# A change to a kernel

A Trainium2 kernel in raw Bass. Each change is traced through the code before it is run; then its result is given, and at the end why.

## The inputs

From the reference program:

~~~python
kernel_name = 'mk_lm_tower_d1_tok_ids768_r4_8b66a6'
~~~

The reference program's inputs, by name, type and shape:

~~~text
x: int32 [4, 512]
L0_tok_emb: float32 [8000, 192]
L0_tok_norm_w: float32 [2, 192]
L0_tok_in_proj_w: float32 [2, 192, 768]
L0_tok_conv_w: float32 [2, 384, 1, 4]
L0_tok_conv_b: float32 [2, 384]
L0_tok_x_proj_w: float32 [2, 384, 44]
L0_tok_dt_proj_w: float32 [2, 12, 384]
L0_tok_dt_proj_b: float32 [2, 384]
L0_tok_A_log: float32 [2, 384, 16]
L0_tok_D: float32 [2, 384]
L0_tok_out_proj_w: float32 [2, 384, 192]
L0_attn_ln_w: float32 [192]
L0_attn_ln_b: float32 [192]
L0_attn_W_in: float32 [13104, 192]
L0_attn_W_dt: float32 [384, 48]
L0_attn_conv_w: float32 [384, 4]
L0_attn_conv_b: float32 [384]
L0_attn_A_log: float32 [384, 16]
L0_attn_Dskip: float32 [384]
L0_attn_dt_bias: float32 [384]
L0_attn_norm_w: float32 [384]
L0_attn_W_res: float32 [384, 192]
L0_attn_W_out: float32 [192, 384]
L0_ffn_w_in: float32 [1024, 192]
L0_ffn_g_in: float32 [192]
L0_ffn_w_out: float32 [192, 512]
L0_ffn_g_out: float32 [512]
~~~

## The kernel

This version passes the check below. Parts that the changes do not touch are left out, as marked.

~~~python
import numpy as np
def build_program(nc, t, out):
    from contextlib import ExitStack
    import concourse.bass as bass
    from concourse import mybir
    f32, bf16, f16 = mybir.dt.float32, mybir.dt.bfloat16, mybir.dt.float16
    i32 = mybir.dt.int32
    ALU, ACT, AX = mybir.AluOpType, mybir.ActivationFunctionType, mybir.AxisListType
    ds = bass.ds
    P = 128
    SEQS, T = t["x"].shape
    VOCAB, DM = t["L0_tok_emb"].shape
    LAYERS, DI, NS = t["L0_tok_A_log"].shape
    K = t["L0_attn_conv_w"].shape[1]
    R = t["L0_tok_dt_proj_w"].shape[1]
    RM = t["L0_attn_W_dt"].shape[1]
    HID = t["L0_ffn_w_out"].shape[1]
    NC = DI // P
# ... lines 19 to 21 left out
    MIX_TILES = 2 * NC + 2
    GROUPS = 2 * NC
    TILES = MIX_TILES + GROUPS * NS
# ... lines 25 to 27 left out
    with ctx:
        ctx.enter_context(nc.allow_non_contiguous_dma(reason="small parameters, one element per partition"))
        used = [0]
        def sb(name, shape, dt):
            n = int(np.prod(shape[1:])) * (4 if dt in (f32, i32) else 2)
            used[0] += (n + 31) // 32 * 32
            return ctx.enter_context(nc.sbuf_tensor(name, list(shape), dt))
        def sem(name):
            return ctx.enter_context(nc.semaphore(name))
        ps = ctx.enter_context(nc.psum_tensor("ps", [P, 8, 512], f32))
        C_BANK, XR_BANK, Z_BANK, DTP_BANK = (4, 7), (5, 6, 5), (6, 6, 6), (6, 5, 6)
        def bank(i, p0=0, p1=P, n=512):
            return ps[p0:p1, i, 0:n]
# ... lines 41 to 99 left out
        zs2 = sb("zs2", [P, 2, NC, T], f32)
        decay = sb("decay", [P, 2, NC, T], f32)
        dbu = sb("dbu", [P, 2, NC, T], f32)
        hs = sb("hs", [P, NC, T], f32)
        b_sb = sb("b_sb", [P, 3, T], f32)
        xr_pad = sb("xr_pad", [P, NC, K - 1 + T], f32)
        xc = sb("xc", [P, NC, T], f32)
# ... lines 107 to 115 left out
        A_mix = sb("A_mix", [P, NC, NS], f32)
        cw_mix = sb("cw_mix", [P, NC, K], f32)
        cb_mix = sb("cb_mix", [P, NC], f32)
        D_mix = sb("D_mix", [P, NC], f32)
        dtb_mix = sb("dtb_mix", [P, NC], f32)
        nw_mix = sb("nw_mix", [P, NC], f32)
        lnp = sb("lnp", [P, 2, 2], f32)
        lnr = sb("lnr", [P, 2, DM], f32)
        sm = sb("sm", [P, 8], f32)
        rmax = sb("rmax", [P, TILES], f32)
        rinv = sb("rinv", [P, 2, NS], f32)
        rraw = sb("rraw", [P, NS], f32)
        scratch = sb("scratch", [P, 64], f32)
        column = [-1]
        consts = sb("consts", [P, 4], f32)
        eps5, eps6, unround, toround = (consts[:, i:i + 1] for i in range(4))
        wcomb = sb("wcomb", [HK, 2, DM], f32)
        wdtT = sb("wdtT", [RM, DI], f32)
        woutT = sb("woutT", [P, NC, DM], f32)
        f_w1T = sb("f_w1T", [HK, 2, 2 * HID], bf16)
        f_w2T = sb("f_w2T", [P, HID // P, DM], bf16)
        f_w = sb("f_w", [P, 8], f32)
        f_bn = sb("f_bn", [P, TT, 6], f32)
        f_ag = sb("f_ag", [P, TT, 2], f32)
        f_mv = sb("f_mv", [P, SEQS * TT, 2], f32)
        f_rows = zs2[:, :, :, :].rearrange("p a c t -> p (a c t)")
        f_w1 = f_rows[:, 0:2 * HID // P * DM].rearrange("p (a k) -> p a k", k=DM)
        f_w2 = f_rows[0:HK, 2 * HID // P * DM:2 * HID // P * DM + 2 * HID].rearrange("p (a n) -> p a n", n=HID)
        f_junk = sp_e[:, :, :].rearrange("p c t -> p (c t)")
        stages = [buf[:, :, :, :].rearrange("p a c t -> p (a c t)")[:, 0:NS * DM].rearrange("p (n k) -> p n k", n=NS) for buf in (decay, xdt2)]
        scaled_a = dbu[:, :, :, :].rearrange("p a c t -> p (a c t)")[:, 0:NS * P].rearrange("p (n k) -> p n k", n=NS)
        scaled_b = delta2[:, :, :, :].rearrange("p a c t -> p (a c t)")[:, 0:NS * P].rearrange("p (n k) -> p n k", n=NS)
        delta_m, xdt_m, zs_m, y_m = delta2[:, 0], xdt2[:, 0], zs2[:, 0], zs2[:, 1]
        b_m = delta2[:, 1]
        splits = xdt2[:, 1].rearrange("p c t -> p (c t)").bitcast(f16).rearrange("p (a t) -> p a t", t=T)
        xh0, xl0, xh1, xl1 = splits[:, 0, :], splits[:, 1, :], splits[:, 2, :], splits[0:DM - P, 3, :]
        hlnT = sp_e
        dthT = sp_e[0:RM, 2, :]
# ... lines 154 to 159 stand in the diff
        def decay_slot(n):
            return decay[:, SLOT[n]] if SLOT[n] < 2 else decay_third
        def dbu_slot(n):
            return dbu[:, SLOT[n]] if SLOT[n] < 2 else dbu_third
        def wait_slot(eng, it, n):
            if not isinstance(it, int) or NS * it + n >= 3:
                eng.wait_ge(scan_done, NS * it + n - AGO[n] + 1)
        def w_steps(q):
            return range(2, 4) if isinstance(q, int) and q == 0 else range(4)
        def w_tiles(q, k, n=4):
            first = 4 * (k - 2) if isinstance(q, int) and q == 0 else q * NS - (NS - 2 * 4) + 4 * k
            return slice(first, first + n) if isinstance(first, int) else ds(first, n)
        def w_before(q, k):
            return 8 * q - 4 + 2 * k
        def w_groups(eng, body):
            body(0, 0)
            body(1, 1)
            with eng.Fori(0, GROUPS // 2 - 1) as i:
                body(2 * i + 2, 0)
                body(2 * i + 3, 1)
            body(GROUPS, 0)
        assert used[0] <= 208 * 1024 - 1024, used[0]
        S = {}
        def s(name):
            if name not in S:
                S[name] = sem(name)
            return S[name]
        scan_done = s("scan_done")
        par_loaded, ids_loaded, first_gathered, gathered = s("par_loaded"), s("ids_loaded"), s("first_gathered"), s("gathered")
        N_PAR, N_MIX_PAR = 6 * LAYERS, 6 + 8
        block = ctx.enter_context(nc.Block())
        @block.sync
        def _(sp):
            def load(dst, src, name="par_loaded"):
                sp.dma_start(dst, src).then_inc(s(name), 16)
# ... lines 195 to 219 left out
            load(A_mix[:, :, :], t["L0_attn_A_log"].rearrange("(c p) n -> p c n", p=P), "mix_par_loaded")
            load(cw_mix[:, :, :], t["L0_attn_conv_w"].rearrange("(c p) k -> p c k", p=P), "mix_par_loaded")
            for dst, name in ((cb_mix, "conv_b"), (D_mix, "Dskip"), (dtb_mix, "dt_bias"), (nw_mix, "norm_w")):
# ... lines 223 to 259 left out
        def _(pool):
# ... lines 261 to 281 left out
            def softplus_sum(nx):
                pool.wait_ge(s("sp_logs"), nx + 1)
                g.tensor_tensor(sp_r, sp_l, sp_r, ALU.add).then_inc(s("sp_summed"), 1)
# ... lines 285 to 301 left out
            def gate(it, par):
# ... lines 303 to 306 left out
                g.tensor_tensor(xc[:, :, :], xc[:, :, :], zs2[:, ds(par, 1), :, :].rearrange("p a c t -> p (a c) t"), ALU.mult).then_inc(s("gated"), 1)
# ... lines 308 to 311 left out
                    unit(it, n)
                    if n == NS - 3:
                        softplus_sum(it + 1)
                xdt_product(it + 1, (it + 1) & 1)
                for n in range(4):
                    unit(it + 1, n)
                    if n == 2:
                        gate(it, it & 1)
            for n in range(4, NS):
                unit(ITS - 1, n)
            gate(ITS - 1, (ITS - 1) & 1)
            pool.wait_ge(s("h_added"), ITS + 2)
            def scale_group(q, odd):
                pool.wait_ge(s("w_rowmax"), q + 1)
                for k in w_steps(q):
                    if not isinstance(q, int) or w_before(q - 1, k) >= 0:
                        pool.wait_ge(s("w_turned"), w_before(q - 1, k) + 2)
                    r = 4 * (k - w_steps(q)[0])
                    rows, put = slice(r, r + 4), slice(4 * k, 4 * k + 4)
                    inv = rinv[:, odd, rows].rearrange("p (n o) -> p n o", o=1)
                    g.tensor_tensor(scaled_a[:, put, :], stages[odd][:, rows, 0:P], inv.to_broadcast([P, 4, P]), ALU.mult)
                    for k0 in (0, DM - P):
                        last = g.tensor_tensor(scaled_b[:, put, k0:k0 + DM - P], stages[odd][:, rows, P:DM], inv.to_broadcast([P, 4, DM - P]), ALU.mult)
                    last.then_inc(s("w_scaled"), 2)
            w_groups(pool, scale_group)
            with pool.Fori(0, SEQS) as b:
                tap = xdt_m[:, 0, :]
                c = NC - 1
                pool.wait_ge(s("m_u_copied"), NC * (b + 1))
                held()
                g.tensor_scalar(xc[:, c, :], xr_pad[:, c, K - 1:], cw_mix[:, c, K - 1:K], cb_mix[:, c:c + 1], ALU.mult, ALU.add)
                for k in range(K - 2, -1, -1):
                    pool.drain()
                    g.tensor_tensor(tap, xr_pad[:, c, k:k + T], cw_mix[:, c, k:k + 1].to_broadcast([P, T]), ALU.mult)
                    pool.drain()
# ... lines 347 to 364 stand in the diff
                for j in range(TT):
                    pool.wait_ge(s("f_y_ready"), TT * b + j + 1)
                    held()
                    g.tensor_tensor(tile_of(f_yg, b, j), f_y[:, j, :], f_g2, ALU.mult).then_inc(s("f_yg_ready"), 1)
        @block.scalar
        def _(act):
            A = nc.scalar.activation
            def held():
                column[0] += 1
                A(scratch[:, column[0]:column[0] + 1], consts[:, 0:1], ACT.Copy)
            xn = tokbuf
            def scale_tokens(nx, b):
                for j in range(TT):
                    A(xn[:, j, 0:DM], h[:, ds(b * TT + j, 1), :].rearrange("p a k -> p (a k)"), ACT.Square, accum_out=stat[:, j:j + 1])
                act.drain()
                A(stat[:, 4:8], stat[:, 0:4], ACT.Ln, bias=eps5, scale=1.0 / DM)
                act.drain()
                A(stat[:, 8:12], stat[:, 4:8], ACT.Exp, scale=-0.5)
                act.drain()
                for j in range(TT):
                    last = A(xn[:, j, 0:DM], h[:, ds(b * TT + j, 1), :].rearrange("p a k -> p (a k)"), ACT.Copy, scale=stat[:, 8 + j:9 + j])
                last.then_inc(s("xn_scaled"), 1)
            def copy_turned(nx, lay):
                act.wait_ge(s("xn_turned"), nx + 1)
                held()
                for a in range(2):
                    last = A(xnT[:, a, :], bank(5 + a, 0, HK), ACT.Copy, scale=nw_tok[:, ds(lay, 1), a])
                last.then_inc(s("xnT_ready"), 1)
            def copy_conv_input(nx, lay, c):
                act.wait_ge(s("xr_done"), NC * nx + c + 1)
                held()
                A(xr_pad[:, c, K - 1:], bank(XR_BANK[c]), ACT.Copy)
                A(xc[:, c, :], bank(XR_BANK[c]), ACT.Identity, scale=cw_tok[:, ds(lay, 1), c, K - 1], bias=cb_tok[:, ds(lay, 1), c]).then_inc(s("xr_copied"), 1)
            def copy_gate(nx, par, c):
                act.wait_ge(s("z_done"), NC * nx + c + 1)
                held()
                A(zs2[:, ds(par, 1), c, :].rearrange("p a t -> p (a t)"), bank(Z_BANK[c]), ACT.Copy).then_inc(s("z_copied"), 1)
            def silu_u(nx, par):
                act.wait_ge(s("conv_done"), nx + 1)
                held()
                A(u2[:, ds(par, 1), :].rearrange("p a t -> p (a t)"), xc[:, :, :].rearrange("p c t -> p (c t)"), ACT.Silu).then_inc(s("u_ready"), 1)
# ... lines 406 to 408 left out
            def copy_projected(nx, par):
                act.wait_ge(s("bc_done"), nx + 1)
                held()
                A(pieces[:, ds(par, 1), :].rearrange("p a t -> p (a t)"), bank(5), ACT.Copy).then_inc(s("pieces_high"), 1)
                A(dtT, bank(5, 0, R), ACT.Copy).then_inc(s("dt_copied"), 1)
            def softplus_parts(nx, lay, chunks):
# ... lines 415 to 423 left out
                A(sp_e[:, :, :], sp_e[:, :, :], ACT.Exp, scale=-1.0)
                act.drain()
                A(sp_l, sp_e[:, :, :], ACT.Ln, bias=1.0).then_inc(s("sp_logs"), 1)
            def unit(it, par, lay, n):
# ... lines 428 to 431 left out
                A(b_sb[:, SLOT[n], :], bank(3), ACT.Copy).then_inc(s("b_copied"), 1)
                for c in range(NC):
                    last = A(decay_slot(n)[:, c, 1:], delta2[:, ds(par, 1), c, 1:].rearrange("p a t -> p (a t)"), ACT.Exp,
                             scale=A_tok[:, ds(lay, 1), c, n])
# ... lines 436 to 442 left out
            A(A_tok[:, :, :, :], A_tok[:, :, :, :], ACT.Exp).then_inc(s("A_exp"), 1)
# ... lines 444 to 486 left out
                for n in range(4):
                    unit(nx, npar, nl, n)
            for n in range(4, NS):
                unit(ITS - 1, (ITS - 1) & 1, LAYERS - 1, n)
            silu_z((ITS - 1) & 1)
            act.wait_ge(s("A_mix_clamped"), 1)
            A(A_mix[:, :, :], A_mix[:, :, :], ACT.Exp).then_inc(s("A_mix_exp"), 1)
            act.wait_ge(s("h_added"), ITS + 2)
            def high_parts(q, odd):
                for k in w_steps(q):
                    for i, W in enumerate((WA, WC)):
                        act.wait_ge(s("w_turned"), w_before(q, k) + i + 1)
                        A(W[:, w_tiles(q, k), :].rearrange("p a o -> p (a o)"), bank(2 * k + i), ACT.Copy).then_inc(s("w_high"), 1)
            w_groups(act, high_parts)
            act.wait_ge(s("f_w_loaded"), 16 * 2)
            A(f_junk, f_w1.rearrange("p a k -> p (a k)"), ACT.Abs, accum_out=f_w[:, 0:1])
            A(xc[0:HK, 0:2, :], f_w2, ACT.Abs, accum_out=f_w[0:HK, 1:2]).then_inc(s("f_wsums"), 1)
            act.wait_ge(s("small_turned"), 1)
            A(woutT[:, :, :], ps[:, 2:5, 0:DM], ACT.Copy)
            A(wdtT[:, :], ps[0:RM, 5, 0:DI], ACT.Copy).then_inc(s("small_copied"), 1)
            act.wait_ge(s("m_combined"), 1)
            A(wcomb[:, :, :], bank(0, 0, HK, 2 * DM).rearrange("p (a k) -> p a k", a=2), ACT.Copy)
            for c in range(NC):
                last = A(woutT[:, c, :], woutT[:, c, :], ACT.Copy, scale=nw_mix[:, c:c + 1])
            last.then_inc(s("m_weights_ready"), 1)
            def m_roots(nb):
                act.wait_ge(s("m_stats1"), nb + 1)
                A(stat[:, 40:44], stat[:, 33:41:2], ACT.Sqrt, bias=eps5).then_inc(s("m_root1"), 1)
                act.wait_ge(s("m_stats2"), nb + 1)
                A(stat[:, 40:44], stat[:, 48:52], ACT.Sqrt, bias=eps5).then_inc(s("m_root2"), 1)
            def m_split(nb):
                act.wait_ge(s("m_turned"), nb + 1)
                for a in range(2):
                    A(xnf[:, a, :], bank(6 + a), ACT.Identity, scale=lnp[:, a, 0:1], bias=lnp[:, a, 1:2])
                act.drain()
                A(xh0, xnf[:, 0, :], ACT.Copy)
# ... lines 523 to 528 stand in the diff
            A(f_w2T[:, :, :], ps[:, 0:2, 0:2 * DM].rearrange("p a (b n) -> p a b n", b=2), ACT.Identity, bias=unround).then_inc(s("f_wT_ready"), 1)
            m_split(0)
            with act.Fori(0, SEQS) as b:
                exp_and_ln()
                act.wait_ge(s("m_dth_done"), b + 1)
                A(dthT, bank(2, 0, RM), ACT.Copy, scale=rmax[0:RM, 2 * NC:2 * NC + 1]).then_inc(s("m_dth_copied"), 1)
                for c in range(NC):
                    act.wait_ge(s("m_u_done"), NC * b + c + 1)
                    A(xr_pad[:, c, K - 1:], bank(M_U_BANK[c]), ACT.Copy, scale=rmax[:, NC + c:NC + c + 1]).then_inc(s("m_u_copied"), 1)
                for c in range(NC):
                    act.wait_ge(s("m_dtp_done"), NC * b + c + 1)
                    bias = dtb_mix[:, c:c + 1]
                    A(e_m[:, c, :], bank(M_DTP_BANK[c]), ACT.Abs, bias=bias)
                    A(r_m[:, c, :], bank(M_DTP_BANK[c]), ACT.Relu, bias=bias).then_inc(s("m_dtp_copied"), 1)
                act.drain()
                A(e_m, e_m, ACT.Exp, scale=-1.0).then_inc(s("m_exps"), 1)
                act.drain()
                A(l_m, e_m, ACT.Ln, bias=1.0).then_inc(s("m_logs"), 1)
# ... lines 547 to 572 stand in the diff
                act.drain()
                A(zs_m, zs_m, ACT.Silu).then_inc(s("m_zs_ready"), 1)
                m_split(b + 1)
                act.wait_ge(s("m_gated"), b + 1)
                A(sq_m, hs[:, :, :], ACT.Square).then_inc(s("m_squared"), 1)
                act.wait_ge(s("m_mean_done"), b + 1)
                A(stat[:, 52:56], bank(M_OUT_BANK + 1)[:, 2 * DM:2 * DM + TT], ACT.Sqrt, bias=eps6, scale=1.0 / DI).then_inc(s("m_root3"), 1)
            act.wait_ge(s("f_stats"), 1)
            A(f_root, f_mv[:, :, 1], ACT.Sqrt, bias=eps5).then_inc(s("f_root1"), 1)
            act.wait_ge(s("f_ms_ready"), 1)
            A(f_root, f_ms, ACT.Sqrt, bias=eps6).then_inc(s("f_root2"), 1)
            act.wait_ge(s("f_qs_ready"), 1)
            with act.Fori(0, SEQS) as b:
                for j in range(TT):
                    fx = f_x[:, ds(b * TT + j, 1), :].rearrange("p a k -> p (a k)")
                    last = A(fx, fx, ACT.Identity, scale=f_qs[:, ds(b * TT + j, 1)], bias=toround)
                last.then_inc(s("f_x_rounded"), 1)
            def silu_gate(b, j):
                act.wait_ge(s("f_up_done"), TT * b + j + 1)
                held()
                A(f_s[:, j, :], bank(2 * j + 1), ACT.Silu, scale=f_dq[:, ds(b * TT + j, 1)]).then_inc(s("f_silu"), 1)
            def square(b, j):
                act.wait_ge(s("f_y_ready"), TT * b + j + 1)
                held()
                A(f_s[:, j, :], f_y[:, j, :], ACT.Square, accum_out=f_ss[:, ds(b * TT + j, 1)])
            with act.Fori(0, SEQS) as b:
                nc.scalar.preload_act_table_set("silu_and_others")
                silu_gate(b, 0)
                for j in range(1, TT):
                    silu_gate(b, j)
                    square(b, j - 1)
                square(b, TT - 1)
                act.drain()
            A(f_root3, f_ss, ACT.Sqrt, bias=eps6, scale=1.0 / HID).then_inc(s("f_root3"), 1)
            act.wait_ge(s("f_qs2_ready"), 1)
            def quantise(b, j):
                tile = f_yg[:, ds(b * TT + j, 1), :].rearrange("p a k -> p (a k)")
                A(tile, tile, ACT.Identity, scale=f_qs2[:, ds(b * TT + j, 1)], bias=toround).then_inc(s("f_y_rounded"), 1)
# ... lines 611 to 614 left out
        def _(dve):
# ... lines 616 to 618 left out
            v.memset(decay[:, :, :, 0:1], 0.0)
# ... lines 620 to 629 left out
            v.tensor_tensor(idf[:, :], idf[:, :], neg[:, :], ALU.add)
# ... lines 631 to 641 left out
            def taps(chunks, cw, ks):
                for k in ks:
                    for c in chunks:
                        last = v.scalar_tensor_tensor(xc[:, c, :], xr_pad[:, c, k:k + T], cw(c, k), xc[:, c, :], ALU.mult, ALU.add)
# ... lines 646 to 663 left out
            def softplus_correction(nx, par):
                dve.wait_ge(s("sp_logs"), nx + 1)
                v.tensor_scalar(xc[:, :, :], sp_e[:, :, :], 1.0, -1.0, ALU.add, ALU.add)
                dve.drain()
                v.tensor_tensor(xc[:, :, :], sp_e[:, :, :], xc[:, :, :], ALU.subtract)
                dve.drain()
            def softplus_total(nx, par):
                dve.wait_ge(s("sp_summed"), nx + 1)
                v.tensor_tensor(flat(delta2, par), sp_r.rearrange("p c t -> p (c t)"), xc[:, :, :].rearrange("p c t -> p (c t)"), ALU.add).then_inc(s("delta_ready"), 1)
            def unit(it, n):
# ... lines 674 to 676 left out
                v.tensor_tensor_scan(hs[:, :, :].rearrange("p c t -> p (c t)"),
                                     decay_slot(n).rearrange("p c t -> p (c t)"),
                                     dbu_slot(n).rearrange("p c t -> p (c t)"), 0.0, ALU.mult, ALU.add).then_inc(scan_done, 1)
# ... lines 680 to 684 left out
                v.tensor_tensor(prod[:, n % 2], hs[:, :, :], ps[:, cb:cb + 1, :].to_broadcast([P, NC, T]), ALU.mult).then_inc(s("c_used"), 1)
            def complete_y(it, lay, par):
                dve.wait_ge(s("summed"), NS * (it + 1))
                uu = u2[:, ds(par, 1), :].rearrange("p a (c t) -> p (a c) t", c=NC)
                for c in range(NC):
                    last = v.scalar_tensor_tensor(xc[:, c, :], uu[:, c, :], D_tok[:, ds(lay, 1), c], bank(c), ALU.mult, ALU.add)
                last.then_inc(s("y_complete"), 1)
            def add_out(name, hb, projected, count, b0):
                dve.wait_ge(s(projected), count)
                hv = hb.rearrange("p (a j) k -> p a j k", a=2)
                v.tensor_tensor(hv, hv, ps[:, b0:b0 + 2, 0:2 * DM].rearrange("p a (j k) -> p a j k", j=2), ALU.add).then_inc(s(name), 1)
# ... lines 696 to 727 left out
            v.memset(rmax[:, :], 1.0)
            v.memset(stages[0][:, 2 * NC:MIX_TILES, :], 0.0)
# ... lines 730 to 732 left out
            v.tensor_scalar(A_mix[:, :, :], A_mix[:, :, :], 81.0, None, ALU.min).then_inc(s("A_mix_clamped"), 1)
# ... lines 734 to 738 left out
            v.tensor_tensor(sm[:, 3:4], sm[:, 2:3], sm[:, 1:2], ALU.add)
# ... lines 740 to 746 left out
            dve.wait_ge(s("A_mix_exp"), 1)
            v.tensor_scalar(A_mix[:, :, :], A_mix[:, :, :], -1.0, None, ALU.mult)
            def row_maxima(q, odd):
                n = 4 * len(w_steps(q))
                dve.drain()
                dve.wait_ge(s(("w_staged_even", "w_staged_odd")[odd]), 32 + 16 * (q // 2) if not odd else 16 * ((q + 1) // 2))
                v.tensor_reduce(rraw[:, 0:n], stages[odd][:, 0:n, :], AX.X, ALU.max, apply_absolute_value=True)
                dve.drain()
                v.tensor_scalar(rraw[:, 0:n], rraw[:, 0:n], TINY, None, ALU.max)
                dve.drain()
                v.tensor_scalar(rmax[:, w_tiles(q, w_steps(q)[0], n)], rraw[:, 0:n], sm[:, 4:5], None, ALU.mult)
                v.reciprocal(rinv[:, odd, 0:n], rraw[:, 0:n]).then_inc(s("w_rowmax"), 1)
            def low_parts(q):
                for k in w_steps(q):
                    done = w_before(q, k)
                    for i, (hi, lo, p0) in enumerate(((WA, WB, 0), (WC, WC, 64))):
                        dve.wait_ge(s("w_high"), done + i + 1)
                        hi_part, lo_part = (W[p0:P, w_tiles(q, k), :].rearrange("p a o -> p (a o)") for W in (hi, lo))
                        v.tensor_tensor(lo_part, bank(2 * k + i, p0, P), hi_part, ALU.subtract).then_inc(s("w_low"), 1)
            def scale_ahead(q, odd):
                if not (isinstance(q, int) and q == GROUPS):
                    row_maxima(q + 1, 1 - odd)
                low_parts(q)
            row_maxima(0, 0)
            w_groups(dve, scale_ahead)
            dve.wait_ge(s("f_wmean"), 1)
            for i, count in ((0, 2 * HID * DM), (1, HID * DM)):
                v.tensor_scalar(f_w[:, 2 + i:3 + i], ps[:, 7, i:i + 1], 1.0 / count, 1e-5, ALU.mult, ALU.max)
            dve.drain()
            v.reciprocal(f_w[:, 4:6], f_w[:, 2:4])
            dve.drain()
            weights = ((f_w1, 0, P), (f_w2, 1, HK))
            for w, i, n in weights:
                v.tensor_scalar(w, w, f_w[0:n, 4 + i:5 + i], 1.0, ALU.mult, ALU.min)
            dve.drain()
            for w, i, n in weights:
# ... lines 783 to 789 stand in the diff
                    return h[:, ds(b * TT + j, 1), :].rearrange("p a k -> p (a k)")
                variance = stat[:, 33:41:2]
                for j in range(TT):
                    v.bn_stats(stat[:, 6 * j:6 * j + 6], hj(j))
                dve.drain()
                for j in range(TT):
                    last = v.bn_aggr(stat[:, 32 + 2 * j:34 + 2 * j], stat[:, 6 * j:6 * j + 6])
                last.then_inc(s("m_stats1"), 1)
                dve.wait_ge(s("m_root1"), nb + 1)
                v.reciprocal(stat[:, 44:48], stat[:, 40:44])
                dve.drain()
                v.tensor_tensor(stat[:, 48:52], variance, stat[:, 44:48], ALU.mult)
                dve.drain()
                v.tensor_tensor(stat[:, 48:52], stat[:, 48:52], stat[:, 44:48], ALU.mult).then_inc(s("m_stats2"), 1)
                for j in range(TT):
                    v.tensor_scalar(hln[:, j, :], hj(j), stat[:, 32 + 2 * j:33 + 2 * j], stat[:, 44 + j:45 + j], ALU.subtract, ALU.mult)
                dve.drain()
                dve.wait_ge(s("m_root2"), nb + 1)
                v.reciprocal(stat[:, 40:44], stat[:, 40:44])
                dve.drain()
                for j in range(TT):
                    for d0, s0, w in ((0, 0, DM), (DM, P, DM - P)):
                        last = v.tensor_scalar(tokbuf[:, j, d0:d0 + w], hln[:, j, s0:s0 + w], stat[:, 40 + j:41 + j], None, ALU.mult)
                last.then_inc(s("m_xhat_ready"), 1)
            def low_halves(nb):
                dve.wait_ge(s("m_high"), nb + 1)
                v.tensor_tensor(xl0, xnf[:, 0, :], xh0, ALU.subtract)
                v.tensor_tensor(xl1, xnf[0:DM - P, 1, :], xh1[0:DM - P, :], ALU.subtract).then_inc(s("m_low"), 1)
            normalise(0, 0)
            low_halves(0)
            dve.drain().then_inc(s("m_h_added"), 1)
            with dve.Fori(0, SEQS) as b:
                dve.wait_ge(s("m_u_copied"), NC * b + NC - 1)
                for c in range(NC - 1):
                    v.tensor_scalar(xc[:, c, :], xr_pad[:, c, K - 1:], cw_mix[:, c, K - 1:K], cb_mix[:, c:c + 1], ALU.mult, ALU.add)
                dve.drain()
                taps(range(NC - 1), lambda c, k: cw_mix[:, c, k:k + 1], range(K - 2, -1, -1))
                dve.wait_ge(s("m_exps"), b + 1)
                v.tensor_scalar(delta_m, e_m, 1.0, -1.0, ALU.add, ALU.add)
                dve.drain()
                v.tensor_tensor(delta_m, e_m, delta_m, ALU.subtract)
                dve.drain()
                v.tensor_tensor(delta_m, r_m, delta_m, ALU.add)
                dve.drain()
                dve.wait_ge(s("m_logs"), b + 1)
                def add_log(c):
                    v.tensor_tensor(delta_m[:, c, :], l_m[:, c, :], delta_m[:, c, :], ALU.add)
                def clip_delta(c):
                    v.tensor_scalar(delta_m[:, c, :], delta_m[:, c, :], 0.0001, 1.0, ALU.max, ALU.min).then_inc(s("m_delta_ready"), 1)
                add_log(0)
                dve.drain()
                for c in range(1, NC):
                    clip_delta(c - 1)
                    add_log(c)
                    dve.drain()
                clip_delta(NC - 1)
                dve.wait_ge(s("m_res_done"), b + 1)
                hv = hseq(b).rearrange("p (a j) k -> p a j k", a=2)
# ... lines 848 to 870 stand in the diff
                low_halves(b + 1)
                dve.wait_ge(s("m_root3"), b + 1)
                v.reciprocal(stat[:, 56:60], stat[:, 52:56])
                dve.drain()
                dve.wait_ge(s("m_out_done"), b + 1)
                for j in range(TT):
                    hj = h[:, ds(b * TT + j, 1), :].rearrange("p a k -> p (a k)")
                    last = v.scalar_tensor_tensor(hj, ps[:, M_OUT_BANK + j // 2, (j % 2) * DM:(j % 2 + 1) * DM], stat[:, 56 + j:57 + j], hj, ALU.mult, ALU.add)
                last.then_inc(s("m_h_added"), 1)
                dve.drain()
                for j in range(TT):
                    v.bn_stats(f_bn[:, j, :], h[:, ds(b * TT + j, 1), :].rearrange("p a k -> p (a k)"))
                dve.drain()
                for j in range(TT):
                    v.bn_aggr(f_ag[:, j, :], f_bn[:, j, :])
                dve.drain()
                v.tensor_copy(f_mv[:, ds(b * TT, TT), :], f_ag[:, :, :])
                dve.drain()
            dve.drain().then_inc(s("f_stats"), 1)
            dve.wait_ge(s("f_root1"), 1)
            v.reciprocal(f_rstd, f_root)
            dve.drain()
            v.tensor_tensor(f_ms, f_mv[:, :, 1], f_rstd, ALU.mult)
            dve.drain()
            v.tensor_tensor(f_ms, f_ms, f_rstd, ALU.mult).then_inc(s("f_ms_ready"), 1)
            dve.wait_ge(s("f_loaded"), 16 * 2)
            with dve.Fori(0, SEQS) as b:
                for j in range(TT):
                    v.scalar_tensor_tensor(f_x[:, ds(b * TT + j, 1), :].rearrange("p a k -> p (a k)"), h[:, ds(b * TT + j, 1), :].rearrange("p a k -> p (a k)"),
                                           f_mv[:, ds(b * TT + j, 1), 0], f_g1, ALU.subtract, ALU.mult)
            dve.drain()
            v.tensor_reduce(f_am, f_x, AX.X, ALU.max, apply_absolute_value=True)
            dve.wait_ge(s("f_root2"), 1)
            v.reciprocal(f_rms, f_root)
            def quant_factors(fac, am, qs, dq, i):
                dve.drain()
                v.tensor_tensor(am, am, fac, ALU.mult)
# ... lines 908 to 923 left out
            def copy_xT(b):
                dve.wait_ge(s("f_turned"), b + 1)
                v.tensor_scalar(f_xT[:, :, b * T:(b + 1) * T], ps[0:HK, 2 * b:2 * b + 2, :], ROUND, None, ALU.subtract).then_inc(s("f_xT_ready"), 1)
# ... lines 927 to 954 left out
            def add_down(b, j):
                hj = h[:, ds(b * TT + j, 1), :].rearrange("p a k -> p (a k)")
                dve.wait_ge(s("f_down_done"), TT * b + j + 1)
                v.scalar_tensor_tensor(hj, bank(4 + j, n=DM), f_dq2[:, ds(b * TT + j, 1)], hj, ALU.mult, ALU.add)
# ... lines 959 to 976 left out
        def _(pe):
# ... lines 978 to 1042 left out
            def project_out(src, w, name, b0, tiles=range(TT)):
                for j in tiles:
                    for c in range(NC):
                        last = mm(ps[:, b0 + j // 2, (j % 2) * DM:(j % 2 + 1) * DM], src[:, c, j * P:(j + 1) * P], w[:, c, :], start=c == 0, stop=c == NC - 1)
# ... lines 1047 to 1063 left out
            with pe.Fori(0, ITS - 1) as it:
# ... lines 1065 to 1093 left out
                project_out(xc, out_w, "out_done", 5, (0, 1))
                unit(nx, npar, 2)
                project_out(xc, out_w, "out_done", 5, (2, 3))
# ... lines 1097 to 1102 left out
            project_out(xc, out_w, "out_done", 5)
# ... lines 1104 to 1117 left out
            mm(ps[:, 7, 0:2], ones[:, :], f_w[:, 0:2], start=True, stop=True).then_inc(s("f_wmean"), 1)
            wo = stages[1][0:HK, NC:NC + 4, :].rearrange("p a k -> p (a k)").rearrange("p (a n) -> p a n", a=2)
            for c in range(NC):
                for a in range(2):
                    tr(ps[:, 2 + c, a * HK:(a + 1) * HK], wo[:, a, c * P:(c + 1) * P], ident[0:HK, 0:HK])
            for c in range(NC):
                last = tr(ps[0:RM, 5, c * P:(c + 1) * P], stages[1][:, NC + 4, c * RM:(c + 1) * RM], ident[:, :])
# ... lines 1125 to 1132 left out
            for a in range(2):
                for r in range(2 * HID // P):
                    tr(ps[0:HK, 4 + 2 * a + r // 4, (r % 4) * P:(r % 4 + 1) * P], f_w1[:, r, a * HK:(a + 1) * HK], ident[:, :])
            for r in range(HID // P):
                for a in range(2):
                    last = tr(ps[:, r // 2, (r % 2) * DM + a * HK:(r % 2) * DM + (a + 1) * HK], f_w2[:, a, r * P:(r + 1) * P], ident[0:HK, 0:HK])
# ... lines 1139 to 1145 left out
                return mm(out_ap, WC[0:DM - P, tile, 0:m], xl1, start=False, stop=True)
            def turn_tokens(nb):
                pe.wait_ge(s("m_xhat_ready"), nb + 1)
                for a in range(2):
                    for j in range(TT):
                        last = tr(bank(6 + a)[:, j * P:(j + 1) * P], tokbuf[:, j, a * P:(a + 1) * P], ident[:, :])
                last.then_inc(s("m_turned"), 1)
                for a in range(2):
                    for j in range(TT):
                        last = tr(ps[0:HK, a, j * P:(j + 1) * P], hln[:, j, a * HK:(a + 1) * HK], ident[:, :])
                last.then_inc(s("m_hln_turned"), 1)
            turn_tokens(0)
            with pe.Fori(0, SEQS) as b:
                pe.wait_ge(s("m_low"), b + 1)
                wide(bank(2, 0, RM), 2 * NC, RM).then_inc(s("m_dth_done"), 1)
                pe.wait_ge(s("m_hlnT_ready"), b + 1)
                for c in range(NC):
                    wide(bank(M_U_BANK[c]), NC + c).then_inc(s("m_u_done"), 1)
                pe.wait_ge(s("m_dth_copied"), b + 1)
                for c in range(NC):
                    mm(bank(M_DTP_BANK[c]), wdtT[:, c * P:(c + 1) * P], dthT, start=True, stop=True).then_inc(s("m_dtp_done"), 1)
                pe.wait_ge(s("m_u_copied"), NC * (b + 1))
                for c in range(NC):
                    wide(bank(M_Z_BANK[c]), c).then_inc(s("m_z_done"), 1)
                pe.wait_ge(s("m_h_added"), b + 1)
                for j in range(TT):
                    for a in range(2):
                        last = mm(ps[:, M_OUT_BANK + j // 2, (j % 2) * DM:(j % 2 + 1) * DM], hlnT[0:HK, a, j * P:(j + 1) * P], wcomb[:, a, :], start=a == 0, stop=a == 1)
                last.then_inc(s("m_res_done"), 1)
                def b_rows(n):
                    for c in range(NC):
                        i = NC * (NS * b + n) + c
                        if n >= 1:
                            pe.wait_ge(s("m_b_copied"), i - NC + 1)
                        wide(bank(c), MIX_TILES + c * NS + n).then_inc(s("m_b_done"), 1)
# ... lines 1181 to 1188 stand in the diff
                b_rows(0)
                for n in range(NS):
                    if n + 1 < NS:
                        b_rows(n + 1)
                    if n == 0:
# ... lines 1194 to 1199 stand in the diff
                pe.wait_ge(s("m_squared"), b + 1)
                for j in range(TT):
                    for c in range(NC):
                        last = mm(bank(M_OUT_BANK + 1)[:, 2 * DM + j:2 * DM + j + 1], sq_m[:, c, j * P:(j + 1) * P], ones[:, 0:1], start=c == 0, stop=c == NC - 1)
                last.then_inc(s("m_mean_done"), 1)
            for b in range(SEQS):
                pe.wait_ge(s("f_q_ready"), b + 1)
                for a in range(2):
                    for j in range(TT):
                        last = tr(ps[0:HK, 2 * b + a, j * P:(j + 1) * P], f_x[:, b * TT + j, a * HK:(a + 1) * HK], ident[:, :])
                last.then_inc(s("f_turned"), 1)
            pe.wait_ge(s("f_xT_ready"), SEQS)
            with pe.Fori(0, SEQS) as b:
                for j in range(TT):
                    pe.wait_ge(s("f_bank_free"), TT * b + j + 1)
                    for half in range(2):
                        for a in range(2):
                            last = mm(bank(2 * j + half), f_xT[:, a, ds((b * TT + j) * P, P)], f_w1T[:, a, half * HID:(half + 1) * HID], start=a == 0, stop=a == 1)
                    last.then_inc(s("f_up_done"), 1)
            def turn_y(b, j):
                pe.wait_ge(s("f_yq_ready"), TT * b + j + 1)
                for r in range(HID // P):
                    last = tr(bank(j)[:, r * P:(r + 1) * P], f_y[:, j, r * P:(r + 1) * P], ident[:, :])
                last.then_inc(s("f_y_turned"), 1)
            def down(b, j):
                pe.wait_ge(s("f_yT_ready"), TT * b + j + 1)
                for r in range(HID // P):
                    last = mm(bank(4 + j, n=DM), f_yT[:, j, r * P:(r + 1) * P], f_w2T[:, r, :], start=r == 0, stop=r == HID // P - 1)
                last.then_inc(s("f_down_done"), 1)
            with pe.Fori(0, SEQS) as b:
                turn_y(b, 0)
                for j in range(1, TT):
                    turn_y(b, j)
                    down(b, j - 1)
                down(b, TT - 1)
# ... lines 1235 to 1248 left out
~~~

## The check

Each version is built for the chip and then run in the instruction-level simulator with its race detector on. The run must end, and the outputs must be finite and agree with the reference within bounds. A version can fail by a data race, a semaphore race, a deadlock, NaN or inf, wrong values, a read of memory that it has not written, or a refusal by the build. The simulator fills memory that was never written with NaN and refuses most reads of bytes that still belong to an earlier tile.

## Change 1, to the kernel above

~~~diff
--- before.py
+++ after.py
@@ -154,6 +154,9 @@
         hln = b_sb[:, :, :].rearrange("p a t -> p (a t)")[:, 0:TT * DM].rearrange("p (j k) -> p j k", j=TT)
         xnf, e_m, r_m, l_m = xc[:, 0:2, :], dbu[:, 0], dbu[:, 1], hs[:, :, :]
         sq_m = dbu[:, 0]
+        M_DECAY_BANK = (6, 7)
+        def m_decay_bank(n, c):
+            return bank(M_DECAY_BANK[(n + c) % 2])
         M_U_BANK, M_DTP_BANK, M_Z_BANK, M_OUT_BANK = (6, 7, 0), (1, 2, 5), (6, 7, 0), 3
         SLOT = [n % 3 for n in range(NS - 1)] + [1]
         AGO = [4, 2, 4] + [3] * (NS - 4) + [2]
@@ -347,18 +350,28 @@
                     last = g.tensor_tensor(xc[:, c, :], xc[:, c, :], tap, ALU.add)
                 last.then_inc(s("m_conv_tail"), 1)
                 pool.drain()
-                for c in range(NC):
-                    pool.wait_ge(s("m_delta_ready"), NC * b + c + 1)
-                    g.tensor_tensor(xdt_m[:, c, :], delta_m[:, c, :], xc[:, c, :], ALU.mult)
-                    pool.drain()
-                    pool.wait_ge(s("m_b_copied"), NC * NS * b + c + 1)
-                    g.tensor_tensor(dbu[:, 0, c, :], xdt_m[:, c, :], b_m[:, c, :], ALU.mult).then_inc(s("m_dbu_done"), 1)
-                for n in range(1, NS):
-                    for c in range(NC):
-                        pool.wait_ge(s("m_b_copied"), NC * (NS * b + n) + c + 1)
-                        if n >= 2 and c == 0:
-                            pool.wait_ge(s("m_scan_done"), NS * b + n - 1)
-                        g.tensor_tensor(dbu[:, n % 2, c, :], xdt_m[:, c, :], b_m[:, c, :], ALU.mult).then_inc(s("m_dbu_done"), 1)
+                def dbu_product(n, c):
+                    if n == 0:
+                        pool.wait_ge(s("m_delta_ready"), NC * b + c + 1)
+                        g.tensor_tensor(xdt_m[:, c, :], delta_m[:, c, :], xc[:, c, :], ALU.mult)
+                        pool.drain()
+                    pool.wait_ge(s("m_b_copied"), NC * (NS * b + n) + c + 1)
+                    if n >= 2:
+                        pool.wait_ge(s("m_scan_done"), NC * (NS * b + n - 2) + c + 1)
+                    g.tensor_tensor(dbu[:, n % 2, c, :], xdt_m[:, c, :], b_m[:, c, :], ALU.mult).then_inc(s("m_dbu_done"), 1)
+                def add_head(n):
+                    if n == 0:
+                        pool.wait_ge(s("m_y_begun"), b + 1)
+                    pool.wait_ge(s("m_head_used"), NS * b + n + 1)
+                    g.tensor_tensor(y_m[:, 0:NC - 1, :], y_m[:, 0:NC - 1, :], decay[:, n % 2, 0:NC - 1, :], ALU.add).then_inc(s("m_head_added"), 1)
+                for c in range(NC):
+                    dbu_product(0, c)
+                for n in range(NS):
+                    if n + 1 < NS:
+                        for c in range(NC):
+                            dbu_product(n + 1, c)
+                    add_head(n)
+                pool.drain()
             def tile_of(buf, b, j):
                 return buf[:, ds(b * TT + j, 1), :].rearrange("p a k -> p (a k)")
             with pool.Fori(0, SEQS) as b:
@@ -523,6 +536,7 @@
                 A(xh1, xnf[:, 1, :], ACT.Copy).then_inc(s("m_high"), 1)
                 act.wait_ge(s("m_hln_turned"), nb + 1)
                 A(hlnT[0:HK, 0:2, :], ps[0:HK, 0:2, :], ACT.Copy).then_inc(s("m_hlnT_ready"), 1)
+            act.wait_ge(s("m_scales_joined"), 1)
             m_roots(0)
             act.wait_ge(s("f_wT_psum"), 1)
             A(f_w1T[:, :, :], ps[0:HK, 4:8, :].rearrange("p (a b) t -> p a (b t)", a=2), ACT.Identity, bias=unround[0:HK])
@@ -547,26 +561,33 @@
                 for c in range(NC):
                     act.wait_ge(s("m_z_done"), NC * b + c + 1)
                     A(zs_m[:, c, :], bank(M_Z_BANK[c]), ACT.Copy, scale=rmax[:, c:c + 1]).then_inc(s("m_z_copied"), 1)
-                def decays(n):
-                    if n >= 2:
-                        act.wait_ge(s("m_scan_done"), NS * b + n - 1)
-                    for c in range(NC):
-                        if n == 0:
-                            act.wait_ge(s("m_delta_ready"), NC * b + c + 1)
-                        last = A(decay[:, n % 2, c, 1:], delta_m[:, c, 1:], ACT.Exp, scale=A_mix[:, c, n:n + 1])
-                    last.then_inc(s("m_decay_ready"), 1)
+                def decays(n, c):
+                    if n == 0:
+                        act.wait_ge(s("m_delta_ready"), NC * b + c + 1)
+                    if NC * n + c >= 2:
+                        act.wait_ge(s("m_scan_done"), NC * (NS * b + n) + c - 1)
+                    A(m_decay_bank(n, c), delta_m[:, c, :], ACT.Exp, scale=A_mix[:, c, n:n + 1]).then_inc(s("m_decay_ready"), 1)
+                def copy_b(n, c):
+                    i = NC * (NS * b + n) + c
+                    act.wait_ge(s("m_b_done"), i + 1)
+                    if n >= 1:
+                        act.wait_ge(s("m_dbu_done"), i - NC + 1)
+                    tile = MIX_TILES + c * NS + n
+                    A(b_m[:, c, :], bank(c), ACT.Copy, scale=rmax[:, tile:tile + 1]).then_inc(s("m_b_copied"), 1)
+                for c in range(NC):
+                    copy_b(0, c)
+                decays(0, 0)
+                decays(0, 1)
                 for n in range(NS):
-                    if n > 0:
-                        decays(n)
-                    for c in range(NC):
-                        i = NC * (NS * b + n) + c
-                        act.wait_ge(s("m_b_done"), i + 1)
-                        if n >= 1:
-                            act.wait_ge(s("m_dbu_done"), i - NC + 1)
-                        tile = MIX_TILES + c * NS + n
-                        A(b_m[:, c, :], bank(c), ACT.Copy, scale=rmax[:, tile:tile + 1]).then_inc(s("m_b_copied"), 1)
-                    if n == 0:
-                        decays(0)
+                    if n + 1 < NS:
+                        copy_b(n + 1, 0)
+                        decays(n, 2)
+                        copy_b(n + 1, 1)
+                        decays(n + 1, 0)
+                        copy_b(n + 1, 2)
+                        decays(n + 1, 1)
+                    else:
+                        decays(n, 2)
                     if n == NS // 2 + 1:
                         m_roots(b + 1)
                         exp_and_ln()
@@ -783,7 +804,8 @@
                 last = v.tensor_scalar(w, w, -1.0, ROUND, ALU.max, ALU.add)
             last.then_inc(s("f_ternary"), 1)
             dve.wait_ge(s("small_copied"), 1)
-            v.memset(decay[:, :, :, 0:1], 0.0)
+            tiles_b, tiles_c = (rmax[:, MIX_TILES + i * NC * NS:MIX_TILES + (i + 1) * NC * NS] for i in range(2))
+            v.tensor_tensor(tiles_b, tiles_b, tiles_c, ALU.mult).then_inc(s("m_scales_joined"), 1)
             dve.drain()
             def normalise(nb, b):
                 def hj(j):
@@ -848,23 +870,27 @@
                 v.tensor_tensor(hv, hv, ps[:, M_OUT_BANK:M_OUT_BANK + 2, 0:2 * DM].rearrange("p a (j k) -> p a j k", j=2), ALU.add).then_inc(s("m_res_added"), 1)
                 dve.wait_ge(s("m_conv_tail"), b + 1)
                 for c in range(NC):
-                    v.tensor_scalar(y_m[:, c, :], xc[:, c, :], D_mix[:, c:c + 1], None, ALU.mult)
+                    last = v.tensor_scalar(y_m[:, c, :], xc[:, c, :], D_mix[:, c:c + 1], None, ALU.mult)
+                last.then_inc(s("m_y_begun"), 1)
                 for n in range(NS):
                     dve.drain()
-                    dve.wait_ge(s("m_decay_ready"), NS * b + n + 1)
-                    dve.wait_ge(s("m_dbu_done"), NC * (NS * b + n + 1))
-                    v.tensor_tensor_scan(hs[:, :, :].rearrange("p c t -> p (c t)"),
-                                         decay[:, n % 2].rearrange("p c t -> p (c t)"),
-                                         dbu[:, n % 2].rearrange("p c t -> p (c t)"), 0.0, ALU.mult, ALU.add).then_inc(s("m_scan_done"), 1)
+                    for c in range(NC):
+                        i = NC * (NS * b + n) + c
+                        dve.wait_ge(s("m_decay_ready"), i + 1)
+                        dve.wait_ge(s("m_dbu_done"), i + 1)
+                        v.tensor_tensor_scan(hs[:, c, :], m_decay_bank(n, c), dbu[:, n % 2, c, :], 0.0, ALU.mult, ALU.add).then_inc(s("m_scan_done"), 1)
                     dve.drain()
-                    for c in range(NC):
-                        tile = MIX_TILES + (NC + c) * NS + n
-                        dve.wait_ge(s("m_c_done"), NC * (NS * b + n) + c + 1)
-                        v.scalar_tensor_tensor(hs[:, c, :], bank(3 + c), rmax[:, tile:tile + 1], hs[:, c, :], ALU.mult, ALU.mult).then_inc(s("m_c_used"), 1)
+                    dve.wait_ge(s("m_c_done"), NC * (NS * b + n) + NC - 1)
+                    if n >= 2:
+                        dve.wait_ge(s("m_head_added"), NS * b + n - 1)
+                    v.tensor_tensor(decay[:, n % 2, 0:NC - 1, :], hs[:, 0:NC - 1, :], ps[:, 3:2 + NC, :], ALU.mult).then_inc(s("m_head_used"), 1)
+                    dve.wait_ge(s("m_c_done"), NC * (NS * b + n) + NC)
+                    v.tensor_tensor(bank(2 + NC), hs[:, NC - 1, :], bank(2 + NC), ALU.mult)
                     dve.drain()
-                    v.tensor_tensor(y_m, y_m, hs[:, :, :], ALU.add)
+                    v.tensor_tensor(y_m[:, NC - 1, :], y_m[:, NC - 1, :], bank(2 + NC), ALU.add).then_inc(s("m_tail_used"), 1)
                     if n == NS // 2:
                         normalise(b + 1, (b + 1) & (SEQS - 1))
+                dve.wait_ge(s("m_head_added"), NS * (b + 1))
                 dve.drain()
                 dve.wait_ge(s("m_zs_ready"), b + 1)
                 v.tensor_tensor(hs[:, :, :], y_m, zs_m, ALU.mult).then_inc(s("m_gated"), 1)
@@ -1181,8 +1207,10 @@
                 def c_rows(n):
                     for c in range(NC):
                         i = NC * (NS * b + n) + c
-                        if n >= 1:
-                            pe.wait_ge(s("m_c_used"), i - NC + 1)
+                        if n >= 1 and c == 0:
+                            pe.wait_ge(s("m_head_used"), NS * b + n)
+                        if n >= 1 and c == NC - 1:
+                            pe.wait_ge(s("m_tail_used"), NS * b + n)
                         wide(bank(3 + c), MIX_TILES + (NC + c) * NS + n).then_inc(s("m_c_done"), 1)
                 pe.wait_ge(s("m_dtp_copied"), NC * (b + 1))
                 pe.wait_ge(s("m_z_copied"), NC * (b + 1))
@@ -1194,6 +1222,7 @@
                         pe.wait_ge(s("m_res_added"), b + 1)
                     c_rows(n)
                 pe.wait_ge(s("m_b_copied"), NC * NS * (b + 1))
+                pe.wait_ge(s("m_scan_done"), NC * NS * (b + 1))
                 turn_tokens(b + 1)
                 pe.wait_ge(s("m_gated"), b + 1)
                 project_out(hs, woutT, "m_out_done", M_OUT_BANK)
~~~

### Trace

1. Inventory of the diff, in order.
 - Names: `M_DECAY_BANK = (6, 7)`; decays move to PSUM banks 6 and 7, chosen by `(n + c) % 2`.
 - Pool: products become `dbu_product(n, c)` with a per-chunk scan wait; new `add_head(n)` adds `decay[:, n % 2, 0:2]` into `y_m[:, 0:2]`; semaphores m_y_begun, m_head_used, m_head_added.
 - Scalar before `m_roots(0)`: a wait on m_scales_joined.
 - Scalar main loop: `decays(n, c)` per chunk, `copy_b(n, c)`, reordered; `m_roots(b + 1)` keeps its place at `n == NS // 2 + 1`.
 - Vector setup: the memset of decay column 0 goes; the B tile scales in rmax are multiplied by the C scales.
 - Vector main loop: one scan per chunk, head product into decay, tail product in place in bank 5.
 - PE: `c_rows` waits on m_head_used and m_tail_used; `turn_tokens(b + 1)` waits for all scans.
 The three-entry bank tuples give NC = 3. NS is written symbolically; the trip numbers below use NS = 16 as an illustration.

2. Decay banks. In sequence order k = 3n + c, and (n + c) % 2 equals k % 2, so banks alternate 6, 7, 6, 7. `act.wait_ge(s("m_scan_done"), NC * (NS * b + n) + c - 1)` is k - 1 increments for b = 0, so scan k - 2, the last reader of that bank, has finished. k = 0 and 1 are ordered after the z copies from banks 6 and 7 because PE waits for m_z_copied before `b_rows(0)` and `copy_b(0, c)` waits for m_b_done, and PE writes nothing else there before `turn_tokens`. At the end, `pe.wait_ge(s("m_scan_done"), NC * NS * (b + 1))` stands before `turn_tokens` writes 6 and 7. No bank conflict comes from here.

3. Operands. ScalarE writes fp32 to PSUM, which is allowed. The scan takes decay from PSUM and dbu from SBUF: one PSUM tensor input, within the limit the Trainium skill gives for VectorE. The head product has hs in SBUF and `ps[:, 3:5, :]`; the tail product reads hs and bank 5; the tail addition reads y_m and bank 5. Each has one PSUM input. Pool's `add_head` touches only SBUF, as an engine without PSUM access must.

4. Is the removed memset needed? Each scan now covers one chunk with initial 0.0, so column 0 is decay × 0 + dbu. `A(m_decay_bank(n, c), delta_m[:, c, :], ...)` writes all 512 columns, so that factor is finite and written. Nothing depends on the zero column.

5. Do the joined scales change values? The state is linear in B for fixed (n, c, partition), so a factor on B comes out on C × h. `v.tensor_tensor(tiles_b, tiles_b, tiles_c, ALU.mult).then_inc(s("m_scales_joined"), 1)` precedes the scalar wait, and the first `copy_b` follows that wait. The scales close.

6. Pool against Vector, n = 0 to 2. `dbu_product(2, c)` waits for 3·0 + c + 1 scans, which is scan (0, c), the previous reader of `dbu[:, 0, c]`. The head product at n = 2 waits m_head_added ≥ 1, so `add_head(0)` has read `decay[:, 0]`. `add_head(0)` waits m_y_begun ≥ 1 and m_head_used ≥ 1. Pool issues `add_head(n - 2)` before `dbu_product(n, c)`, so the Vector's wait cannot depend on a later Pool instruction. No cycle lies between these two.

7. PE against Vector. `c_rows(n)` for c = 0 waits m_head_used ≥ n; for c = 2 it waits m_tail_used ≥ n. Bank 4 is covered by the same head increment as bank 3. Vector waits m_c_done ≥ 3n + 2 for banks 3 and 4, then 3n + 3 for bank 5. `b_rows(n + 1)` needs only m_b_copied of step n. This is sound.

8. Scalar order, first trips at b = 0. `copy_b(0, 0..2)`, `decays(0, 0)`, `decays(0, 1)`. Trip 0: `copy_b(1, 0)` needs m_dbu_done ≥ 1; `decays(0, 2)` is k = 2 and needs m_scan_done ≥ 1; `decays(1, 0)` needs 2; `decays(1, 1)` needs 3. So trip n now asks for scans of step n itself: `decays(n, 2)` requires 3n + 1 scans, which includes scan (n, 0). Formerly `decays(n)` asked for scans only up to step n - 2. Does anything on the scalar queue owe Vector a result before step n begins?

9. The middle trip answers that. With NS // 2 = 8, Vector finishes step 8 with 27 scan increments. Then `if n == NS // 2:` runs `normalise(b + 1, ...)` inside its queue. With nb = 1, it emits m_stats1 and meets `dve.wait_ge(s("m_root1"), nb + 1)`, which is m_root1 ≥ 2.
 `m_roots(0)` gave the first increment. The second is `m_roots(b + 1)`, placed by `if n == NS // 2 + 1:` after the body of scalar trip 9.

10. Can scalar reach the end of trip 9? Trip 8 is fine: `decays(9, 0)` needs 26 scans and `decays(9, 1)` needs 27, both available. Trip 9 opens with `copy_b(10, 0)`. Its m_b_done comes from `b_rows(10)`, issued after `c_rows(8)`, which needs head and tail of step 7; m_dbu_done (9, 0) comes from Pool after `add_head(7)`. Both are available.
 Next is `decays(9, 2)`, k = 29, waiting m_scan_done ≥ 3·9 + 2 - 1 = 28. The count is 27. The 28th increment is scan (9, 0), which Vector issues only after `normalise` returns.
 Vector waits for m_root1 from scalar, and scalar waits for scan (9, 0) from Vector. Each engine's instruction stream stops at its wait.

11. Is there a way around it? The two printed increments of m_root1 in this phase are the `m_roots` calls; the `f_root1` semaphore is another name. Every printed line places `m_roots(b + 1)` after `decays(9, 2)`. The result does not depend on NS = 16: for p = NS // 2 + 1 within the loop, `decays(p, 2)` is called in both branches and needs 3p + 1 scans, while Vector has issued 3p when it enters `normalise`. Nor does timing matter, as both waits are fixed by program order.

12. In the previous order the same place closed: trip 9 called `decays(9)` with m_scan_done ≥ 8 whole-step scans, that is step 7, which Vector has passed. Then `copy_b`-style waits needed dbu of step 8 only. The reordering is therefore what created the cycle.

13. Remaining places. hs chunks are separated by `dve.drain()` before the head product and before the next scans. y_m[:, 0:2] belongs to Pool after m_y_begun and y_m[:, 2] to Vector; the gate waits m_head_added ≥ NS(b + 1). `copy_b(n, c)` waits for m_dbu_done of (n - 1, c) before overwriting `b_m[:, c]`. Nothing before step 9 of the first sequence shows an unordered pair.

14. Weighing: no data race, illegal operand or wrong value was found ahead of the middle trip. The circular wait between `decays(NS // 2 + 1, 2)` and `normalise(b + 1, ...)` is certain on every schedule and is met in the first sequence. The forecast is a deadlock.

Verdict before the run: it deadlocks (chance of passing: 3 in 100).

### Result

The version failed with a data race.

~~~text
RaceCondition: Single-core race (core 0)
READ(zs2) without proper synchronization with prior op WRITE(zs2) which is Pool instruction #300, but this READ is only synchronized with Pool instructions through #299.
Prior Instruction I-655 :  PL TensorTensor wait:S[m_head_used]>=R[Pool_tmp_637] out=[dt.float32@zs2_set+1536:[[3072, 128], [1, 1024]]] in=[dt.float32@zs2_set+1536:[[3072, 128], [1, 1024]], dt.float32@decay_set:[[3072, 128], [1, 1024]]] op=AluOpType.add  update:S[m_head_added]++1
Current Instruction I-676 :  PL TensorTensor wait:S[m_head_used]>=R[Pool_tmp_656] out=[dt.float32@zs2_set+1536:[[3072, 128], [1, 1024]]] in=[dt.float32@zs2_set+1536:[[3072, 128], [1, 1024]], dt.float32@decay_set+1536:[[3072, 128], [1, 1024]]] op=AluOpType.add  update:S[m_head_added]++1
~~~

## Trying a fix

Both instructions in the message are Pool additions into `y_m`, which is `zs2[:, 1]`, hence offset 1536. I-655 reads `decay[:, 0]`, so it is `add_head(0)`; I-676 reads `decay[:, 1]`, so it is `add_head(1)`. The second reads the sum written by Pool #300, yet is ordered only through #299. Its m_head_used wait orders no earlier addition, as Vector asks for m_head_added only from n = 2, always one addition behind. The new `add_head` lines lack a drain. One at their head covers every step; longer Vector waits would couple the queues.

The cycle of trace steps 9 and 10 stands behind it: `decays(9, 2)` needs 28 scans, Vector enters `normalise` with 27 and awaits `m_roots(b + 1)`. That call must end trip `NS // 2`.

~~~diff
--- before.py
+++ after.py
@@ -361,4 +361,5 @@
                     g.tensor_tensor(dbu[:, n % 2, c, :], xdt_m[:, c, :], b_m[:, c, :], ALU.mult).then_inc(s("m_dbu_done"), 1)
                 def add_head(n):
+                    pool.drain()
                     if n == 0:
                         pool.wait_ge(s("m_y_begun"), b + 1)
@@ -589,5 +590,5 @@
                     else:
                         decays(n, 2)
-                    if n == NS // 2 + 1:
+                    if n == NS // 2:
                         m_roots(b + 1)
                         exp_and_ln()
~~~

The drain completes each addition before the next reads `y_m`, and it adds no cross-engine wait. With roots after trip 8, scalar has asked for at most 27 scans, all issued before `normalise`; `decays(8, 2)` and the copies for step 9 precede the roots, so Vector can reach its m_root1 wait. No count or space changes. The remaining risk is a later race in the reordered loop that the first message hid; the printed waits appear to cover the shared banks and buffers. Chance of passing: 85 in 100.

The patched version passed the check.

The run passed with both hunks together, so neither is proven alone, and the patched version was not run on a chip. By the code, the drain orders each addition and the earlier roots break the cycle. The drain also makes each addition wait for the products just before it. "orders no earlier addition" is false from n = 2: the m_head_used wait then covers the additions up to `add_head(n - 2)`, not `add_head(n - 1)`.

## Why change 1 failed

The checker's rule, from the message, is that Pool queue order alone does not order a read after a write: a drain or a wait covering the write must stand between. Before the change Vector did this sum, with `dve.drain()` before each addition.

The second rule is that no engine may wait for work queued behind a wait that it releases only later in its own queue. Whole-step decay buffers two steps deep had kept scalar's waits clear of that.

On a chip the checker alone likely objects. Both operands start at the same partition and span 128, so each core rereads its own partitions, and the Trainium skill says a core starts the next instruction after finishing its share. It warns only of different cores.

The trace in hindsight. Step 13 failed: "Nothing before step 9 of the first sequence shows an unordered pair." It gave `y_m[:, 0:2]` to Pool and assumed that one owner means ordered accesses. Step 6 checked Pool only against Vector. Listing the Pool queue as `add_head(0)`, three products of step 2, `add_head(1)` would have shown the pair. The conv tail on the same engine puts `pool.drain()` between dependent operations.

The deadlock of steps 9 to 11 recounts correctly. No run shows it, since the race stopped the failing run earlier, but program order makes it certain. The patched version does not have it: `if n == NS // 2:` issues `m_roots(b + 1)` after `decays(9, 1)`. Step 12 is wrong to name the reordering as what created the cycle: the two one-chunk banks make `decays(9, 2)` wait for scan (9, 0). The error in step 14 was ranking it first with no race found; the racing pair comes at step 1, well before step 8.

To carry over. When an in-place accumulation moves to Pool, check each addition against the previous one on Pool itself: a drain or a wait that covers that addition's completion is needed for the race checker. Do this for the first trips before ranking a deadlock met in a middle trip.
